# A change to a kernel

A Trainium2 kernel in raw Bass. Each change is traced through the code before it is run; then its result is given, and at the end why.

## The inputs

The reference program's inputs, by name, type and shape:

~~~text
L0_attn_x: float32 [8, 512, 128]
L0_attn_w_qkv: float32 [128, 384]
L0_attn_w_out: float32 [128, 128]
L0_attn_b_out: float32 [128]
L0_ffn_w_gate: float32 [352, 128]
L0_ffn_w_up: float32 [352, 128]
L0_ffn_w_down: float32 [128, 352]
L1_attn_Wq: float32 [128, 128]
L1_attn_bq: float32 [128]
L1_attn_Wk: float32 [128, 128]
L1_attn_bk: float32 [128]
L1_attn_Wv: float32 [128, 128]
L1_attn_bv: float32 [128]
L1_attn_Wo: float32 [128, 128]
L1_attn_bo: float32 [128]
L1_ffn_Wr1: float32 [128, 32]
L1_ffn_br1: float32 [32]
L1_ffn_Wr2: float32 [32, 8]
L1_ffn_br2: float32 [8]
L1_ffn_Ws1: float32 [128, 512]
L1_ffn_bs1: float32 [512]
L1_ffn_Ws2: float32 [512, 128]
L1_ffn_bs2: float32 [128]
L1_ffn_We1: float32 [8, 128, 512]
L1_ffn_be1: float32 [8, 512]
L1_ffn_We2: float32 [8, 512, 128]
L1_ffn_be2: float32 [8, 128]
~~~

## The kernel

This version passes the check below. Parts that the changes do not touch are left out, as marked.

~~~python
import concourse.bass as bass
from concourse import mybir
from concourse.alu_op_type import AluOpType as ALU
from contextlib import ExitStack
FP32 = mybir.dt.float32
BF16 = mybir.dt.bfloat16
I32 = mybir.dt.int32
U32 = mybir.dt.uint32
ACT = mybir.ActivationFunctionType
AX = mybir.AxisListType
P = 128
B, T = 8, 512
NT = T // P
NH, HD = 16, 8
NP = 3
NQK = NP * NP - 1
HALF = NQK * HD
VW = HD + 1
HG = 4
NG = NH // HG
NB = NG // 2
F0 = 352
FC = [(0, 128), (128, 128), (256, 96)]
QB = 16
NE, FE = 9, 512
NX = NE - 1
EC = FE // P
NTILE = (2 * T + NX * (P - 1)) // P
TG = 4
NTG = (NTILE + TG - 1) // TG
NW = 4
WROW = FE + EC + FE
EPS = 1e-5
SCALE = 1.0 / float(HD) ** 0.5
NRING, NACC, NMX = 2, 2, 2
NEX = 3
NPAIR = NH * NT // 2
SLOTS = NG * NT
LEAD = 3
XT_SLOT, QK_SLOT, HT_SLOT = 6, 8, 12
M0_SLOT = 13
M1_TILE = NTILE - 2
COMBINE_SLOT = SLOTS - 3
M0_IN_PROJECTION = 4
M0_STEPS = [2, 2, 2, 2, 2, 2]
M0_TILES = [2, 2]
ROUND = 1.5 * 2.0 ** 30
TWO_ONES = 1.0 + 127 * 2.0 ** -16
def head(g, j):
    return (g // 2 * HG + j) * 2 + g % 2
def main_rows(u):
    return slice(u * HALF, u * HALF + HALF)
def rest_rows(u):
    return slice(HALF - HD, HALF) if u else slice(HALF, HALF + HD)
def max_row(u, a):
    return HALF - HD - 2 + a if u else HALF + HD + a
def score_rows(u):
    return slice(0, P) if u else slice(0, HALF + HD + 2)
class Ring:
    def __init__(self, banks, ahead, turn, last):
        self.banks = banks
        self.uses = {"ahead": ahead, "turn": turn, "last": last}
        self.index = {part: {name: n for n, name in enumerate(names)} for part, names in self.uses.items()}
    def count(self, part, bank, until=None):
        n = len(self.uses[part]) if until is None else until
        return len(range(bank, n, self.banks))
    def at(self, part, it, name):
        n = self.index[part][name]
        bank = n % self.banks
        before = self.count(part, bank, n)
        if part != "ahead":
            before = it * self.count("turn", bank) + (self.count("ahead", bank) + before)
        return bank, before
    def start(self, part, it, bank):
        return 0 if part == "ahead" else it * self.count("turn", bank) + self.count("ahead", bank)
def maxima_of_step(n):
    first = M0_IN_PROJECTION + sum(M0_STEPS[:n])
    return range(first, first + M0_STEPS[n])
def maxima_of_tile(i):
    if i < M1_TILE:
        return [(1, pair) for pair in range(NPAIR * i // M1_TILE, NPAIR * (i + 1) // M1_TILE)]
    first = M0_IN_PROJECTION + sum(M0_STEPS) + sum(M0_TILES[:i - M1_TILE])
    return [(0, first + n) for n in range(M0_TILES[i - M1_TILE])]
def tiles_of_group(g):
    return range(TG * g, min(TG * g + TG, NTILE))
def maxima_of_slot(k):
    first = 2 * (M0_IN_PROJECTION + sum(M0_STEPS) + sum(M0_TILES))
    left, slots = 2 * NPAIR - first, M0_SLOT - 1
    n = [] if k == 0 or k >= M0_SLOT else range(first + left * (k - 1) // slots, first + left * k // slots)
    return [(i // (2 * NT) * 2 + i % 2, i // 2 % NT) for i in n]
def ring_uses():
    def ffn_up(t):
        return [("gate", t), ("up", t)]
    def attention_out(l, after_sums=(), after_oT=(), after_aT=()):
        return [*after_sums, *[("oT", l, t) for t in range(0, NT, 2)], *after_oT, ("aT", l), *after_aT, ("out", l)]
    def turn(last):
# ... lines 97 to 103 left out
        for i in range(NTILE):
            if i == M1_TILE:
                r += ["m1"]
            r += [("Ht", i)]
            if i % TG == TG - 2 and i // TG + 1 < NTG:
                r += [("X", i // TG + 1)]
        for k in range(SLOTS):
# ... lines 111 to 114 left out
    def lead():
        return [("E", 0, k, i) for k in range(LEAD) for i in range(HG // 2)]
# ... lines 117 to 129 left out
    acc = [("pv", 0, n) for n in range(NB)]
    acc += ["o", "mb"] + [("O", g) for g in range(NTG)] + [("pv", 1, n) for n in range(NB)]
    return (Ring(NRING, ahead, turn(False), turn(True)), Ring(NACC, [], acc, acc),
            Ring(NMX, [("M", 0, pair) for pair in range(NPAIR)] + lead(), pairs(False), pairs(True)))
def two_layers(nc, x, w_qkv, w_out0, b_out0, w_gate, w_up, w_down, wqT, wkT, wvT, woT, bq, bk, bv, bo,
               wr1, br1, wr2, br2, w1, b1, w2, b2, wx, scratch, rest, x_sorted, o_sorted, out):
    ring, accs, mxs = ring_uses()
    ctx = ExitStack()
    with ctx:
        def sb(name, shape, dt=FP32):
            return ctx.enter_context(nc.sbuf_tensor(name, shape, dt))
        def sem(name):
            return ctx.enter_context(nc.semaphore(name))
# ... lines 143 to 163 left out
        x_sb = sb("x_sb", [P, NT, P])
        xn = [sb("xn0", [P, NT, P]), sb("xn1", [P, NT, P])]
        xnT = [sb("xnT0", [P, T]), sb("xnT1", [P, T])]
        stats = sb("stats", [P, NT, 6])
# ... lines 168 to 186 left out
        xqT = sb("xqT", [P, T])
        binade = sb("binade", [P, T])
        NQ = T // QB
        amax, qsc, qrs = sb("amax", [P, NQ]), sb("qsc", [P, NQ]), sb("qrs", [P, NQ])
        r1_sb = sb("r1_sb", [32, T])
        lg, lsort, le = sb("lg", [P, NT, 8]), sb("lsort", [P, NT, 8]), sb("le", [P, NT, 8])
        lidx, lidxf = sb("lidx", [P, NT, 8], U32), sb("lidxf", [P, NT, 8])
        gsum, gpair, e2, tg = sb("gsum", [P, NT]), sb("gpair", [P, NT, 2]), sb("e2", [P, NT]), sb("tg", [P, NT, 2])
        wa, wb = sb("wa", [P, NT, 8]), sb("wb", [P, NT, 8])
        chosen, choices = sb("chosen", [P, 2, NT, NX]), sb("choices", [P, NT, NX])
        padded, padded_below, start = sb("padded", [P, NX]), sb("padded_below", [P, NX, NX]), sb("start", [P, NX])
        place, place_b = sb("place", [P, NT, NX]), sb("place_b", [P, NT, NX])
        slot_f, slot = sb("slot_f", [P, 2, NT]), sb("slot", [P, 2, NT], U32)
        starts_by, tile_row = sb("starts_by", [P, NTILE, NX - 1]), sb("tile_row", [P, NTILE])
        wx_row = sb("wx_row", [P, NTILE], U32)
        xs = sb("xs", [P, NTILE, P])
        xsT = sb("xsT", [P, 2, TG * P])
        moe = xs[:, 0:2 * NT, :].rearrange("p (n t) c -> p n t c", n=2)
        w9 = sb("w9", [P, NT, NE])
        w9T = r1_sb[0:NE, :]
        rb = [ctx.enter_context(nc.psum_tensor(f"ring{i}", [P, 512], FP32)) for i in range(NRING)]
        acc = [ctx.enter_context(nc.psum_tensor(f"sums{i}", [P, 512], FP32)) for i in range(NACC)]
        mx = [ctx.enter_context(nc.psum_tensor(f"mx{i}", [P, 2, 512], FP32)) for i in range(NMX)]
        ring_full = [sem(f"ring_full{i}") for i in range(NRING)]
        ring_free = [sem(f"ring_free{i}") for i in range(NRING)]
        acc_free = [sem(f"acc_free{i}") for i in range(NACC)]
        mx_full = [sem(f"mx_full{i}") for i in range(NMX)]
        mx_free = [sem(f"mx_free{i}") for i in range(NMX)]
        weights_in, fp4_in = sem("weights_in"), sem("fp4_in")
        qkv0_in = sem("qkv0_in")
        consts_set, vec_set = sem("consts_set"), sem("vec_set")
        fp4_done, ones_set = sem("fp4_done"), sem("ones_set")
        x_in, x_used = sem("x_in"), sem("x_used")
        var_ready = [sem("var_ready0"), sem("var_ready1")]
        rstd_ready = [sem("rstd_ready0"), sem("rstd_ready1")]
        xn_ready = [sem("xn_ready0"), sem("xn_ready1")]
        res_ready = sem("res_ready")
        qk_split, p3_ready = sem("qk_split"), sem("p3_ready")
        scratch_out = sem("scratch_out")
        stack_in = [[sem(f"stack_in{l}_{hp}") for hp in range(NH // 2)] for l in range(2)]
        rest_in = [sem("rest_in0"), sem("rest_in1")]
        nm_row_in = [sem("nm_row_in0"), sem("nm_row_in1")]
        low_rows_in = sem("low_rows_in")
        pv_done = sem("pv_done")
        xq_ready, h_ready = sem("xq_ready"), sem("h_ready")
        lgd_ready, le_ready, gd_ready, e2_ready = sem("lgd_ready"), sem("le_ready"), sem("gd_ready"), sem("e2_ready")
        w9_ready = sem("w9_ready")
        mb_done, o_done = sem("mb_done"), sem("o_done")
        route_consts, xs_zero = sem("route_consts"), sem("xs_zero")
        choice_ready, slots_ready = sem("choice_ready"), sem("slots_ready")
        xs_out, xs_in = sem("xs_out"), [sem(f"xs_in{g}") for g in range(NTG)]
        wx_in = [sem(f"wx_in{i}") for i in range(NW)]
        tile_done, os_out, moe_in = sem("tile_done"), sem("os_out"), sem("moe_in")
        macc_free = sem("macc_free")
        N_WEIGHT_DMAS, N_FP4_DMAS, N_STORES, N_STACK, N_ROWS = 17, 7, 16 * 8, 16 * 4, 16 * 4
        def wait(eng, s, value):
            if type(value) is not int or value > 0:
                eng.wait_ge(s, value)
        def nth(l, b):
            if l == 0:
                return b * 2 if type(b) is not int or b > 0 else 1
            return b * 2 + 2 if type(b) is int and b == B - 1 else b * 2 + 3
        def read_out(eng, part, it, name):
            bank, before = ring.at(part, it, name)
            eng.wait_ge(ring_free[bank], before + 1)
        def pair_read_out(eng, part, it, name):
            bank, before = mxs.at(part, it, name)
            eng.wait_ge(mx_free[bank], before + 1)
        def sums_read_out(eng, part, it, name):
            bank, before = accs.at(part, it, name)
            eng.wait_ge(acc_free[bank], before + 2)
        def slots_before(l, b):
            return b * (2 * SLOTS) + l * SLOTS
        def ex_buffer(l, k):
            return (2 + k + (1 - l) * SLOTS) % NEX
        block = ctx.enter_context(nc.Block())
        x_rows, out_rows = x.rearrange("b t c -> (b t) c"), out.rearrange("b t c -> (b t) c")
        @block.sync
        def _(sp):
            for dst, src in [(x_sb[:, :, :], None), (wqkv_sb[:, :], w_qkv), (wo_sb[0][:, :], w_out0), (wo_sb[1][:, :], woT),
                             (bo_sb[0][:, :], b_out0.partition_broadcast(P)),
                             (wq1_sb[:, :], wqT), (wk1_sb[:, :], wkT), (wv1_sb[:, :], wvT),
                             (bqk_sb[:, 0:1], bq.rearrange("(p a) -> p a", a=1)),
                             (bqk_sb[:, 1:2], bk.rearrange("(p a) -> p a", a=1)),
                             (bv_sb[:, :], bv.partition_broadcast(P)),
                             (wr1_sb[:, :], wr1), (br1_sb[:, :], br1.rearrange("(p a) -> p a", a=1)),
                             (wr2_sb[:, :], wr2), (br2_sb[:, :], br2.partition_broadcast(P)),
                             (b1_sb[:, :], b1), (b2_sb[:, :], b2)]:
                if src is None:
                    sp.dma_start(dst, x[0].rearrange("(t p) c -> p t c", p=P)).then_inc(x_in, 16)
                elif src is w_qkv:
                    sp.dma_start(dst, src).then_inc(qkv0_in, 16)
                else:
                    sp.dma_start(dst, src).then_inc(weights_in, 16)
            registers = []
            def fixed(value):
                if type(value) is int:
                    return value
                register = sp.alloc_register(f"fixed{len(registers)}")
                registers.append(register)
                sp.reg_mov(register, value)
                return sp.snap(register)
            def x_values(b):
                return fixed(b), fixed(b * T)
            def load_x(values):
                used, row = values
                sp.wait_ge(x_used, used)
                sp.wait_ge(xn_ready[0], used)
                sp.dma_start(x_sb[:, :, :], x_rows[bass.ds(row, T), :].rearrange("(t p) c -> p t c", p=P)).then_inc(x_in, 16)
            def stack_values(l, b):
                return fixed(nth(l, b)), fixed(nth(l, b) * N_STORES)
# ... lines 298 to 319 left out
            def read_out_values(part, it, name):
                bank, before = ring.at(part, it, name)
                return ring_free[bank], fixed(before + 1)
            def load_max_rows(l, values):
                sp.wait_ge(*values)
                max_rows_of(l, 0, NH, nm_row_in[l])
            def max_rows_of(l, first, last, done):
                for a in range(2):
                    for u in range(2):
                        r = max_row(u, a)
                        sp.dma_start(qs[l][r:r + 1, first + u:last:2, :], nm_hl[u:last - first:2, a, :]).then_inc(done, 16)
# ... lines 331 to 363 left out
        def _(pool):
# ... lines 365 to 371 left out
                      allow_small_or_imprecise_dtypes=True).then_inc(consts_set, 1)
            pool.memset(minus_half[:, :], -0.5).then_inc(consts_set, 1)
            pool.wait_ge(consts_set, 5)
            def rstd_of(l, b):
                pool.wait_ge(var_ready[l], b + 1)
                pool.tensor_tensor(rstd[:, :], veps[:, :], minus_half[:, :], ALU.pow).then_inc(rstd_ready[l], 1)
            def residual0(b):
                for t in range(NT):
                    last = pool.tensor_tensor(acc0[:, t, :], x_sb[:, t, :], bo_sb[0][:, :], ALU.add)
                last.then_inc(x_used, 1)
            def residual1(b):
                pool.wait_ge(macc_free, b * 16 + 16)
                for t in range(NT):
                    last = pool.tensor_tensor(macc[:, t, :], x1[:, t, :], bo_sb[1][:, :], ALU.add)
                last.then_inc(res_ready, 1)
            def third_part(l, b):
                pool.wait_ge(qk_split, nth(l, b))
                for m in range(2):
                    last = pool.tensor_tensor(parts[:, 2, m, :], qk_f[:, m, :], parts[:, 1, m, :], ALU.subtract)
                last.then_inc(p3_ready, 1)
            def route_constants():
                pool.memset(ones[:, :], 1.0).then_inc(route_consts, 1)
                pool.memset(earlier[:, :], 1.0).then_inc(route_consts, 1)
                pool.memset(below[:, :, :], 1.0).then_inc(route_consts, 1)
                pool.memset(xs[:, :, :], 0.0).then_inc(route_consts, 1)
                pool.iota(tile_start[:, :], pattern=[[P, NTILE]], base=0, channel_multiplier=0,
                          allow_small_or_imprecise_dtypes=True).then_inc(route_consts, 1)
                pool.iota(row[:, :], pattern=[[0, 1]], base=0, channel_multiplier=1,
                          allow_small_or_imprecise_dtypes=True).then_inc(route_consts, 1)
                pool.wait_ge(route_consts, 6)
                pool.affine_select(out=earlier[:, :], in_=earlier[:, :], compare_op=ALU.is_gt, fill=0.0,
                                   base=0, pattern=[[1, P]], channel_multiplier=-1).then_inc(route_consts, 1)
                pool.affine_select(out=below[:, :, :], in_=below[:, :, :], compare_op=ALU.is_gt, fill=0.0,
                                   base=0, pattern=[[1, NX], [-1, NX]], channel_multiplier=0).then_inc(route_consts, 1)
                pool.dma_start(x_sorted.rearrange("(i p) c -> p i c", p=P), xs[:, :, :]).then_inc(xs_zero, 16)
            def fetch_weights(it, i):
                n = it * NTILE + i
                if n >= NW:
                    pool.wait_ge(tile_done, n - NW + 1)
                pool.indirect_dma_start(wx_sb[n % NW][:, :], None, wx, bass.IndirectOffsetOnAxis(ap=wx_row[:, i:i + 1], axis=0)).then_inc(wx_in[n % NW], 16)
            def store_tiles(part, it, g):
                bank, before = accs.at(part, it, ("O", g))
                pool.wait_ge(acc_free[bank], before + 2)
                tiles = tiles_of_group(g)
                rows = o_sorted[tiles.start * P:tiles.stop * P, :].rearrange("(i p) c -> p i c", p=P)
                pool.dma_start(rows, xs[:, tiles.start:tiles.stop, :]).then_inc(os_out, 16)
            def experts(part, it):
                pool.wait_ge(slots_ready, it + 1)
                for n in range(2):
                    for t in range(NT):
                        pool.indirect_dma_start(x_sorted, bass.IndirectOffsetOnAxis(ap=slot[:, n, t:t + 1], axis=0), xn[1][:, t, :], None).then_inc(xs_out, 16)
                fetch_weights(it, 0)
                fetch_weights(it, 1)
                pool.wait_ge(xs_out, (it + 1) * 16 * 2 * NT)
                for g in range(NTG):
                    tiles = tiles_of_group(g)
                    rows = x_sorted[tiles.start * P:tiles.stop * P, :].rearrange("(i p) c -> p i c", p=P)
                    pool.dma_start(xs[:, tiles.start:tiles.stop, :], rows).then_inc(xs_in[g], 16)
                for i in range(2, NTILE):
                    if i >= 2 * TG and i % TG == 0:
                        store_tiles(part, it, i // TG - 2)
                    fetch_weights(it, i)
                store_tiles(part, it, NTG - 2)
                store_tiles(part, it, NTG - 1)
                pool.wait_ge(os_out, (it + 1) * 16 * NTG)
                for n in range(2):
                    for t in range(NT):
                        pool.indirect_dma_start(moe[:, n, t, :], None, o_sorted, bass.IndirectOffsetOnAxis(ap=slot[:, n, t:t + 1], axis=0)).then_inc(moe_in, 16)
            def store_out(part, it):
                read_out(pool, part, it, ("out", 1))
                pool.dma_start(out_rows[bass.ds(it * T, T), :].rearrange("(t p) c -> p t c", p=P), macc[:, :, :]).then_inc(macc_free, 16)
            def set_ones(l):
                for n, (rows, first, value) in enumerate([(qs[l][0:HALF], 1, 0.0), (ks[l][0:32], 1, 0.0),
                                                          (ks[l][32:HALF], 1, TWO_ONES), (ks[l][HALF:HALF + 32], 0, TWO_ONES)]):
                    pool.memset(rows[:, first:NH:2, :].bitcast(FP32), value).then_inc(ones_set, 1)
                    pool.wait_ge(ones_set, l * 4 + n + 1)
            rstd_of(0, 0)
            pool.wait_ge(rstd_ready[0], 1)
            set_ones(0)
            third_part(0, 0)
            pool.wait_ge(p3_ready, 1)
            set_ones(1)
            route_constants()
            pool.wait_ge(xs_zero, 16)
            pool.wait_ge(weights_in, 16 * N_WEIGHT_DMAS)
            residual0(0)
            for it in range(B - 1):
                rstd_of(0, it + 1)
                third_part(0, it + 1)
                rstd_of(1, it)
                residual0(it + 1)
                residual1(it)
                third_part(1, it)
                experts("turn", it)
                store_out("turn", it)
            rstd_of(1, B - 1)
            residual1(B - 1)
            third_part(1, B - 1)
            experts("last", B - 1)
            store_out("last", B - 1)
            pool.wait_ge(macc_free, 16 * B + 16)
        @block.scalar
        def _(act):
            def from_ring(part, it, name):
                bank, before = ring.at(part, it, name)
                act.wait_ge(ring_full[bank], before + 1)
                return rb[bank], ring_free[bank]
            def copy_out(part, it, name, dst, rows=P, width=T):
                bank, free = from_ring(part, it, name)
                act.copy(dst, bank[0:rows, 0:width]).then_inc(free, 1)
            def values0(part, it):
                bank, free = from_ring(part, it, "v0")
                if part != "ahead":
                    act.wait_ge(pv_done, slots_before(1, it))
                act.copy(vs[0][:, :, :, VW:VW + HD].rearrange("p t h d -> p (t h) d"),
                         bank[:, :].rearrange("p (n d) -> p n d", d=HD)).then_inc(free, 1)
            def gates(part, it, t):
                bank, free = from_ring(part, it, ("gate", t))
                if t >= 2:
                    read_out(act, part, it, ("up", t - 2))
                act.activation(sg[:, t % 2, :], bank[:, 0:F0], ACT.Silu).then_inc(free, 1)
# ... lines 493 to 500 left out
            def ffn_hidden(part, it, chunks):
                for c in chunks:
                    n = FC[c][1]
                    copy_out(part, it, f"hT{c}", hqT[0:n, c, :], rows=n)
            def buffer_free(l, b, k):
                if type(b) is not int or slots_before(l, b) + k >= NEX:
                    act.wait_ge(pv_done, slots_before(l, b) + (k - (NEX - 1)))
            def exponentials(l, part, it, b, k):
                if l == 1 and k == 1:
                    act.wait_ge(o_done, it + 1)
                elif l == 1 and k == 2:
                    act.wait_ge(tile_done, it * NTILE + NTILE)
                elif l == 0 or k >= NEX:
                    buffer_free(l, b, k)
                for i in range(HG // 2):
                    bank, before = mxs.at(part, it, ("E", l, k, i))
                    act.wait_ge(mx_full[bank], before + 1)
                    act.activation(ex[:, ex_buffer(l, k), 2 * i:2 * i + 2, :], mx[bank][:, :, :], ACT.Exp, scale=SCALE).then_inc(mx_free[bank], 1)
            def sorted_tokens(part, it, g):
                copy_out(part, it, ("X", g), xsT[:, g % 2, 0:len(tiles_of_group(g)) * P], width=len(tiles_of_group(g)) * P)
            def tile_silu(part, it, i):
                n = it * NTILE + i
                bank, free = from_ring(part, it, ("Ht", i))
                if n >= TG:
                    act.wait_ge(tile_done, n - TG + 1)
                for c in range(EC):
                    last = act.activation(ex[:, 1, c, i % TG * P:i % TG * P + P], bank[:, c * P:(c + 1) * P], ACT.Silu,
                                          bias=wx_sb[n % NW][:, FE + c:FE + c + 1])
                last.then_inc(free, 1)
            def tiles_out(part, it, g):
                tiles = tiles_of_group(g)
                act.wait_ge(tile_done, it * NTILE + tiles.stop)
                bank = accs.at(part, it, ("O", g))[0]
                act.copy(xs[:, tiles.start:tiles.stop, :].rearrange("p i c -> p (i c)"), acc[bank][:, 0:len(tiles) * P]).then_inc(acc_free[bank], 1)
            def turn(it, part):
                last = part == "last"
                for k in range(LEAD, SLOTS):
                    if k == XT_SLOT + 1 and not last:
                        copy_out(part, it, "xT0", xnT[0][:, :])
                    if k == QK_SLOT + 1 and not last:
                        qk_out(0, part, it, it + 1)
                    if k == HT_SLOT + 1:
                        ffn_hidden(part, it, (0, 1))
                    if k == HT_SLOT + 3:
                        ffn_hidden(part, it, (2,))
                    exponentials(0, part, it, it, k)
                if last:
                    copy_out(part, it, ("aT", 0), attT[:, :])
                    copy_out(part, it, "xT1", xnT[1][:, :])
                else:
                    copy_out(part, it, "xqT", xqT[:, :])
                    values0(part, it)
                    gates(part, it, 0)
                    copy_out(part, it, ("aT", 0), attT[:, :])
                    gates(part, it, 1)
                    gates(part, it, 2)
                    gates(part, it, 3)
                    copy_out(part, it, "xT1", xnT[1][:, :])
                qk_out(1, part, it, it)
                bank, free = from_ring(part, it, "r1")
                act.activation(r1_sb[:, :], bank[0:32, :], ACT.Relu, bias=br1_sb[:, 0:1]).then_inc(free, 1)
                act.wait_ge(pv_done, slots_before(1, it))
                for c in range(EC):
                    bank, free = from_ring(part, it, ("H", c))
                    act.activation(ex[:, 0, c, :], bank[:, :], ACT.Silu, bias=b1_sb[:, c:c + 1]).then_inc(free, 1)
                    if c == 1:
                        act.wait_ge(lgd_ready, it + 1)
                        act.activation(le[:, :, :], le[:, :, :], ACT.Exp).then_inc(le_ready, 1)
                act.wait_ge(gd_ready, it + 1)
                act.activation(e2[:, :], e2[:, :], ACT.Tanh, scale=0.25).then_inc(e2_ready, 1)
                copy_out(part, it, "wT", w9T[:, :], rows=NE)
                sorted_tokens(part, it, 0)
                for i in range(NTILE):
                    tile_silu(part, it, i)
                    if i % TG == TG - 2 and i // TG + 1 < NTG:
                        sorted_tokens(part, it, i // TG + 1)
                    if i % TG == 1 and i >= TG:
                        tiles_out(part, it, i // TG - 1)
                exponentials(1, part, it, it, 0)
                tiles_out(part, it, NTG - 1)
                for k in range(1, SLOTS):
                    exponentials(1, part, it, it, k)
                if not last:
                    exponentials(0, part, it, it + 1, 0)
                    exponentials(0, part, it, it + 1, 1)
                copy_out(part, it, ("aT", 1), attT[:, :])
                if not last:
                    exponentials(0, part, it, it + 1, 2)
            act.wait_ge(consts_set, 1)
            for a, w in ((0, w_gate), (3, w_up)):
                for c, (f, n) in enumerate(FC):
                    act.dma_start(work[0:n, (a + c) * P:(a + c + 1) * P], w[f:f + n, :]).then_inc(fp4_in, 16)
            act.dma_start(work[:, 6 * P:6 * P + F0], w_down).then_inc(fp4_in, 16)
            copy_out("ahead", 0, "xT0", xnT[0][:, :])
            qk_out(0, "ahead", 0, 0)
            values0("ahead", 0)
            for name, dst in (("wg", wgT), ("wu", wuT)):
                copy_out("ahead", 0, name, dst[:, :], width=F0)
            bank, free = from_ring("ahead", 0, "wd")
            act.copy(wdT[:, 0:2, :], bank[:, 0:2 * P].rearrange("p (c n) -> p c n", c=2))
            act.copy(wdT[0:FC[2][1], 2, :], bank[0:FC[2][1], 2 * P:3 * P]).then_inc(free, 1)
            copy_out("ahead", 0, "xqT", xqT[:, :])
            for t in range(NT):
                gates("ahead", 0, t)
            for k in range(LEAD):
                exponentials(0, "ahead", 0, 0, k)
            act.wait_ge(weights_in, 16 * N_WEIGHT_DMAS)
            for it in range(B - 1):
                turn(it, "turn")
            turn(B - 1, "last")
        @block.vector
        def _(dve):
            def from_ring(part, it, name):
                bank, before = ring.at(part, it, name)
                dve.wait_ge(ring_full[bank], before + 1)
                return rb[bank], ring_free[bank]
            def norm_stats(l, b):
                src = x_sb if l == 0 else x1
# ... lines 619 to 625 left out
                dve.drain()
                dve.tensor_scalar(veps[:, :], mv[:, :, 1], EPS, None, ALU.add).then_inc(var_ready[l], 1)
            def norm_apply(l, b):
                src = x_sb if l == 0 else x1
                dve.wait_ge(rstd_ready[l], b + 1)
                for t in range(NT):
                    last = dve.tensor_scalar(xn[l][:, t, :], src[:, t, :], mv[:, t, 0:1], rstd[:, t:t + 1], ALU.subtract, ALU.mult)
                last.then_inc(xn_ready[l], 1)
            def split_qk(l, part, it, b):
# ... lines 635 to 641 left out
            def values1(part, it):
                bank, free = from_ring(part, it, "v1")
                dve.tensor_tensor(vs[1][:, :, :, VW:VW + HD], bank[:, :].rearrange("p (t h d) -> p t h d", t=NT, d=HD),
                                  bv_sb[:, :].rearrange("p (h d) -> p h d", d=HD).unsqueeze(1).broadcast_to([P, NT, NH, HD]),
                                  ALU.add).then_inc(free, 1)
            def quantize(dst, src, n):
# ... lines 648 to 650 left out
                def each(a):
                    return a[:, 0:nb].unsqueeze(2).broadcast_to([P, nb, QB])
# ... lines 653 to 657 left out
                dve.drain()
                dve.tensor_scalar(qrs[:, 0:nb], qrs[:, 0:nb], 1.0 - 2.0 ** -23, None, ALU.mult)
                dve.drain()
                dve.tensor_tensor(d3, s3, each(qrs), ALU.mult)
                dve.drain()
                dve.tensor_scalar(e2d.bitcast(I32), dst.bitcast(I32), 0x7F800000, None, ALU.bitwise_and)
                dve.drain()
                dve.tensor_scalar(e2d, e2d, 1.0, 1.5 * 2.0 ** 22, ALU.max, ALU.mult)
# ... lines 666 to 671 left out
            def quantize_x(b):
                dve.drain()
                quantize(xq[:, :, :].rearrange("p t c -> p (t c)"), xn[0][:, :, :].rearrange("p t c -> p (t c)"), T).then_inc(xq_ready, 1)
            def ffn_up(part, it, t):
                read_out(dve, part, it, ("gate", t))
                bank, free = from_ring(part, it, ("up", t))
                dve.tensor_tensor(h_sb[:, t, :], sg[:, t % 2, :], bank[:, 0:F0], ALU.mult).then_inc(free, 1)
            def ffn_down(part, it, b):
                bank, free = from_ring(part, it, "down")
                dve.wait_ge(x_used, b + 1)
                a = acc0[:, :, :].rearrange("p t c -> p (t c)")
                dve.tensor_tensor(a, a, bank[:, :], ALU.add).then_inc(free, 1)
            def maxima(l, part, it, pair):
                h, t = pair // NT * 2, pair % NT
                bank, before = mxs.at(part, it, ("M", l, pair))
                dve.wait_ge(mx_full[bank], before + 1)
                dve.tensor_reduce(nm[l][:, t, h:h + 2], mx[bank][:, :, :], AX.X, ALU.max, negate=True).then_inc(mx_free[bank], 1)
            def tile_maxima(part, it, h, t):
                bank, free = from_ring(part, it, ("T", h, t))
                dve.tensor_reduce(nm[0][:, t, h:h + 1], bank[:, :], AX.X, ALU.max, negate=True).then_inc(free, 1)
            def max_rows(l, part, it, b):
                if l == 1:
                    dve.wait_ge(nm_row_in[0], b * N_ROWS + N_ROWS)
                else:
                    wait(dve, nm_row_in[1], b * N_ROWS)
                split_rows(part, it, f"m{l}", NH)
            def split_rows(part, it, name, rows):
                bank, free = from_ring(part, it, name)
                dve.tensor_copy(nm_hl[0:rows, 0, :], bank[0:rows, :])
                dve.drain()
                dve.tensor_tensor(nm_hl[0:rows, 1, :], bank[0:rows, :], nm_hl[0:rows, 0, :], ALU.subtract).then_inc(free, 1)
            def sums_out(l, part, it, n):
                dve.wait_ge(pv_done, slots_before(l, it) + (n + 1) * (2 * NT))
                bank = accs.at(part, it, ("pv", l, n))[0]
                dve.tensor_copy(pv_sb[:, n, :], acc[bank][:, :]).then_inc(acc_free[bank], 1)
# ... lines 707 to 715 left out
            def add_projection(l, part, it):
                bank, free = from_ring(part, it, ("out", l))
                res, dst = (acc0, x1) if l == 0 else (macc, macc)
                dve.tensor_tensor(dst[:, :, :].rearrange("p t c -> p (t c)"), res[:, :, :].rearrange("p t c -> p (t c)"),
                                  bank[:, :], ALU.add).then_inc(free, 1)
            def router(part, it):
# ... lines 722 to 727 left out
                dve.drain()
                dve.tensor_tensor(le[:, :, :], lsort[:, :, :], lsort[:, :, 0:1].broadcast_to([P, NT, 8]), ALU.subtract).then_inc(lgd_ready, 1)
            def choose(part, it):
                for t in range(NT):
                    dve.max_index(lidx[:, t, :], lsort[:, t, :], lg[:, t, :])
                dve.drain()
                dve.tensor_copy(lidxf[:, :, :], lidx[:, :, :])
                dve.drain()
                for n in range(2):
                    dve.tensor_tensor(chosen[:, n, :, :], iota8[:, :].unsqueeze(1).broadcast_to([P, NT, NX]),
                                      lidxf[:, :, n:n + 1].broadcast_to([P, NT, NX]), ALU.is_equal)
                dve.drain()
                dve.tensor_tensor(choices[:, :, :], chosen[:, 0, :, :], chosen[:, 1, :, :], ALU.add).then_inc(choice_ready, 1)
            def places(part, it):
                bank, free = from_ring(part, it, "rank")
                n_before, n_all = bank[:, 0:NT * NX].rearrange("p (t e) -> p t e", e=NX), bank[:, NT * NX:(NT + 1) * NX]
                dve.tensor_scalar(padded[:, :], n_all, (P - 1) / 2.0, ROUND, ALU.add, ALU.add)
                dve.drain()
                dve.tensor_scalar(padded[:, :], padded[:, :], ROUND, None, ALU.subtract)
                dve.drain()
                dve.tensor_tensor(padded_below[:, :, :], below[:, :, :], padded[:, :].unsqueeze(1).broadcast_to([P, NX, NX]), ALU.mult)
                dve.drain()
                dve.tensor_reduce(start[:, :], padded_below[:, :, :], AX.X, ALU.add)
                dve.drain()
                dve.tensor_tensor(place[:, :, :], n_before, start[:, :].unsqueeze(1).broadcast_to([P, NT, NX]), ALU.add).then_inc(free, 1)
                dve.tensor_tensor(starts_by[:, :, :], start[:, 1:NX].unsqueeze(1).broadcast_to([P, NTILE, NX - 1]),
                                  tile_start[:, :].unsqueeze(2).broadcast_to([P, NTILE, NX - 1]), ALU.is_le)
                dve.drain()
                dve.tensor_tensor(place_b[:, :, :], place[:, :, :], chosen[:, 0, :, :], ALU.add)
                dve.tensor_reduce(tile_row[:, :], starts_by[:, :, :], AX.X, ALU.add)
                dve.drain()
                dve.tensor_tensor(place[:, :, :], place[:, :, :], chosen[:, 0, :, :], ALU.mult)
                dve.tensor_tensor(place_b[:, :, :], place_b[:, :, :], chosen[:, 1, :, :], ALU.mult)
                dve.tensor_scalar(tile_row[:, :], tile_row[:, :], float(P), row[:, 0:1], ALU.mult, ALU.add)
                dve.drain()
                dve.tensor_reduce(slot_f[:, 0, :], place[:, :, :], AX.X, ALU.add)
                dve.tensor_reduce(slot_f[:, 1, :], place_b[:, :, :], AX.X, ALU.add)
                dve.tensor_copy(wx_row[:, :], tile_row[:, :])
                dve.drain()
                dve.tensor_copy(slot[:, :, :], slot_f[:, :, :]).then_inc(slots_ready, 1)
            def gate_difference(part, it):
                dve.wait_ge(le_ready, it + 1)
                dve.tensor_reduce(gsum[:, :], le[:, :, :], AX.X, ALU.add)
                dve.drain()
                dve.reciprocal(gsum[:, :], gsum[:, :])
                dve.drain()
                dve.tensor_tensor(gpair[:, :, :], le[:, :, 0:2], gsum[:, :].unsqueeze(2).broadcast_to([P, NT, 2]), ALU.mult)
                dve.drain()
                dve.tensor_tensor(e2[:, :], gpair[:, :, 0], gpair[:, :, 1], ALU.subtract).then_inc(gd_ready, 1)
            def router_weights(part, it):
                dve.wait_ge(e2_ready, it + 1)
                dve.tensor_scalar(tg[:, :, 0], e2[:, :], 0.5, 0.5, ALU.mult, ALU.add)
                dve.tensor_scalar(tg[:, :, 1], e2[:, :], -0.5, 0.5, ALU.mult, ALU.add)
                dve.drain()
                for n, dst in ((0, wa), (1, wb)):
                    dve.tensor_tensor(dst[:, :, :], chosen[:, n, :, :], tg[:, :, n:n + 1].broadcast_to([P, NT, NX]), ALU.mult)
                dve.drain()
                dve.tensor_tensor(w9[:, :, 1:NE], wa[:, :, :], wb[:, :, :], ALU.add).then_inc(w9_ready, 1)
            def add_sums(part, it, name):
                dve.drain()
                m = macc[:, :, :].rearrange("p t c -> p (t c)")
                bank = accs.at(part, it, name)[0]
                dve.tensor_tensor(m, m, acc[bank][:, :], ALU.add).then_inc(acc_free[bank], 1)
            def add_shared(part, it):
                dve.wait_ge(res_ready, it + 1)
                dve.wait_ge(o_done, it + 1)
                add_sums(part, it, "o")
            def add_biases(part, it):
                dve.wait_ge(mb_done, it + 1)
                add_sums(part, it, "mb")
            def add_experts(part, it):
                dve.wait_ge(moe_in, (it + 1) * 16 * 2 * NT)
                for n in range(2):
                    dve.drain()
                    for t in range(NT):
                        dve.scalar_tensor_tensor(macc[:, t, :], moe[:, n, t, :], tg[:, t, n:n + 1], macc[:, t, :], ALU.mult, ALU.add)
                dve.drain()
            def turn(part, it):
                last = part == "last"
                def step_maxima(n):
                    for pair in [] if last else maxima_of_step(n):
                        maxima(0, part, it, pair)
                def hidden(t):
                    quantize(h_sb[:, t, :], h_sb[:, t, :], F0).then_inc(h_ready, 1)
                if not last:
                    norm_stats(0, it + 1)
                hidden(0)
                if not last:
                    norm_apply(0, it + 1)
                hidden(1)
                hidden(2)
                hidden(3)
                if not last:
                    split_qk(0, part, it, it + 1)
                    quantize_x(it + 1)
                sums_out(0, part, it, 0)
                ffn_down(part, it, it)
                sums_out(0, part, it, 1)
                attention_out(0, part, it)
                if not last:
                    ffn_up(part, it, 0)
                    maxima(0, part, it, 0)
                    ffn_up(part, it, 1)
                add_projection(0, part, it)
                dve.drain()
                norm_stats(1, it)
                if not last:
                    ffn_up(part, it, 2)
                norm_apply(1, it)
                if not last:
                    ffn_up(part, it, 3)
                if not last:
                    maxima(0, part, it, 1)
                values1(part, it)
                if not last:
                    for pair in range(2, M0_IN_PROJECTION):
                        maxima(0, part, it, pair)
                split_qk(1, part, it, it)
                router(part, it)
                choose(part, it)
                step_maxima(0)
                places(part, it)
                gate_difference(part, it)
                step_maxima(1)
                router_weights(part, it)
                step_maxima(2)
                add_shared(part, it)
                step_maxima(3)
                step_maxima(4)
                step_maxima(5)
                add_biases(part, it)
                for i in range(NTILE):
                    if i == M1_TILE:
                        max_rows(1, part, it, it)
                    for l, pair in maxima_of_tile(i):
                        if l == 1 or not last:
                            maxima(l, part, it, pair)
                for k in range(SLOTS):
                    if not last:
                        if k == M0_SLOT:
                            max_rows(0, part, it, it + 1)
                        for tile in maxima_of_slot(k):
                            tile_maxima(part, it, *tile)
                    if k == 2 * NT:
                        sums_out(1, part, it, 0)
                    if k == COMBINE_SLOT:
                        add_experts(part, it)
                sums_out(1, part, it, 1)
                attention_out(1, part, it)
                add_projection(1, part, it)
            def quantize_weights(n):
                start, width = n * 3 * P, min(3 * P, 6 * P + F0 - n * 3 * P)
                quantize(work[:, start:start + width], work[:, start:start + width], width).then_inc(fp4_done, 1)
            for l in range(2):
                dve.memset(vs[l][:, :, :, :], 0.0)
            dve.drain()
            for l in range(2):
                dve.memset(vs[l][:, :, :, VW + HD:2 * VW], 1.0)
            for bank in range(NACC):
                dve.memset(acc[bank][:, :], 0.0).then_inc(acc_free[bank], 1)
            dve.memset(w9[:, :, 0:1], 1.0).then_inc(vec_set, 1)
            norm_stats(0, 0)
            norm_apply(0, 0)
            dve.wait_ge(fp4_in, 16 * N_FP4_DMAS)
            dve.wait_ge(consts_set, 5)
            quantize_weights(0)
            split_qk(0, "ahead", 0, 0)
            quantize_weights(1)
            quantize_weights(2)
            quantize_x(0)
            for pair in range(2):
                maxima(0, "ahead", 0, pair)
            for t in range(NT):
                ffn_up("ahead", 0, t)
                maxima(0, "ahead", 0, t + 2)
            for pair in range(NT + 2, NPAIR):
# ... lines 904 to 914 left out
        def _(pe):
            def to_ring(part, it, name):
                bank, before = ring.at(part, it, name)
                wait(pe, ring_free[bank], before)
                return rb[bank], ring_full[bank]
            def transpose_tiles(part, it, name, src, cols=P):
                bank, full = to_ring(part, it, name)
                for t in range(NT):
                    last = pe.transpose(bank[0:cols, t * P:(t + 1) * P], src(t), ident[:, :])
                last.then_inc(full, 1)
            def product(part, it, name, lhsT, rhs, rows=P, width=T):
                bank, full = to_ring(part, it, name)
                pe.matmul(bank[0:rows, 0:width], lhsT, rhs, start=True, stop=True).then_inc(full, 1)
            def token_product(part, it, name, src, w, width=P):
                bank, full = to_ring(part, it, name)
                for t in range(NT):
                    last = pe.matmul(bank[:, t * width:(t + 1) * width], src[:, t * P:(t + 1) * P], w, start=True, stop=True)
                last.then_inc(full, 1)
            def norm0(part, it, b):
                pe.wait_ge(xn_ready[0], b + 1)
                transpose_tiles(part, it, "xT0", lambda t: xn[0][:, t, :])
            def qk0(part, it):
                read_out(pe, part, it, "xT0")
                product(part, it, "q0", wqkv_sb[:, 0:P], xnT[0][:, :])
                product(part, it, "k0", wqkv_sb[:, P:2 * P], xnT[0][:, :])
            def v0(part, it):
                token_product(part, it, "v0", xnT[0], wqkv_sb[:, 2 * P:3 * P])
            def quantized_x(part, it, b):
                pe.wait_ge(xq_ready, b + 1)
                transpose_tiles(part, it, "xqT", lambda t: xq[:, t, :])
            def gate(part, it, t):
                if t == 0:
                    read_out(pe, part, it, "xqT")
                product(part, it, ("gate", t), xqT[:, t * P:(t + 1) * P], wgT[:, :], width=F0)
            def up(part, it, t):
                product(part, it, ("up", t), xqT[:, t * P:(t + 1) * P], wuT[:, :], width=F0)
            def ffn_up(part, it, t):
                gate(part, it, t)
                up(part, it, t)
            def ffn_hidden(part, it, chunks):
                pe.wait_ge(h_ready, it * NT + NT)
                for c in chunks:
                    f, n = FC[c]
                    transpose_tiles(part, it, f"hT{c}", lambda t: h_sb[:, t, f:f + n], cols=n)
# ... lines 959 to 966 left out
            def to_pair(part, it, name):
                bank, before = mxs.at(part, it, name)
                wait(pe, mx_free[bank], before)
                return mx[bank], mx_full[bank]
# ... lines 971 to 977 left out
            def products(l, bank, h, t):
                r = main_rows(h % 2)
                return pe.matmul(bank, qs[l][r, h, t * P:(t + 1) * P], ks[l][r, h, :], start=True, stop=True)
            def tile_maxima(part, it, h, t):
                if (h % 2, t) == (0, 0):
                    pe.wait_ge(stack_in[0][h // 2], (it + 2) * N_STACK)
                bank, full = to_ring(part, it, ("T", h, t))
                products(0, bank[:, :], h, t).then_inc(full, 1)
# ... lines 986 to 993 left out
            def first_max_rows(name, first, last_pair):
                for pair in (last_pair - 1, last_pair):
                    pair_read_out(pe, "ahead", 0, ("M", 0, pair))
                transpose_tiles("ahead", 0, name, lambda t: nm[0][:, t, first:first + NH // 2], cols=NH // 2)
            def to_sums(part, it, name):
                bank, before = accs.at(part, it, name)
                pe.wait_ge(acc_free[bank], before + 1)
# ... lines 1001 to 1016 left out
            def scores(l, bank, k, j):
                h, s = head(k // NT, j), k % NT
                r = score_rows(h % 2)
                return pe.matmul(bank, ks[l][r, h, s * P:(s + 1) * P], qs[l][r, h, :], start=True, stop=True)
            def score_pair(l, part, it, k, i):
                bank, full = to_pair(part, it, ("E", l, k, i))
                scores(l, bank[:, 0, :], k, 2 * i)
                scores(l, bank[:, 1, :], k, 2 * i + 1).then_inc(full, 1)
            def slot_scores(l, part, it, k):
                for i in range(HG // 2):
                    score_pair(l, part, it, k, i)
# ... lines 1028 to 1052 left out
            def shared_hidden(part, it, c):
                product(part, it, ("H", c), w1_sb[:, c * P:(c + 1) * P], xnT[1][:, :])
# ... lines 1055 to 1074 left out
            def sorted_tokens(part, it, g):
                pe.wait_ge(xs_in[g], (it + 1) * 16)
                bank, full = to_ring(part, it, ("X", g))
                for i in tiles_of_group(g):
# ... lines 1079 to 1090 left out
            def tile_out(part, it, i):
# ... lines 1092 to 1096 left out
                for c in range(EC):
                    last = pe.matmul(acc[bank][:, i % TG * P:i % TG * P + P], ex[:, 1, c, i % TG * P:i % TG * P + P],
                                     wx_sb[n % NW][:, FE + EC + c * P:FE + EC + (c + 1) * P], start=c == 0, stop=c == EC - 1)
                last.then_inc(tile_done, 1)
            def turn(part, it):
                last_turn = part == "last"
# ... lines 1103 to 1129 left out
                pe.wait_ge(xn_ready[1], it + 1)
                transpose_tiles(part, it, "xT1", lambda t: xn[1][:, t, :])
                for pair in [] if last_turn else range(NT - 1, M0_IN_PROJECTION):
                    maxima(0, part, it, it + 1, pair)
# ... lines 1134 to 1140 left out
                token_product(part, it, "lg", r1_sb, wr2_sb[:, :], width=8)
                def step_maxima(n):
                    for pair in [] if last_turn else maxima_of_step(n):
                        maxima(0, part, it, it + 1, pair)
                shared_hidden(part, it, 1)
                step_maxima(0)
                shared_hidden(part, it, 2)
                shared_hidden(part, it, 3)
                ranks(part, it)
                step_maxima(1)
                shared_out(part, it, 0)
                shared_out(part, it, 1)
                step_maxima(2)
                shared_out(part, it, 2)
                shared_out(part, it, 3)
                step_maxima(3)
                pe.wait_ge(w9_ready, it + 1)
                transpose_tiles(part, it, "wT", lambda t: w9[:, t, :], cols=NE)
                step_maxima(4)
                output_biases(part, it)
                step_maxima(5)
                sorted_tokens(part, it, 0)
                for i in range(NTILE):
# ... lines 1164 to 1167 left out
                    for l, pair in pairs[:2]:
                        maxima(l, part, it, it if l else it + 1, pair)
                    if i % TG == TG - 2 and i // TG + 1 < NTG:
                        sorted_tokens(part, it, i // TG + 1)
                    if i >= 1:
# ... lines 1173 to 1238 left out
def kernel(**inputs):
# ... lines 1240 to 1242 left out
    def a(name):
        return np.asarray(inputs[name])
    arrays = {
# ... lines 1246 to 1253 left out
        "wx": np.concatenate([a("L1_ffn_We1"), a("L1_ffn_be1").reshape(NX, EC, P).transpose(0, 2, 1),
                              a("L1_ffn_We2").reshape(NX, EC, P, P).transpose(0, 2, 1, 3).reshape(NX, P, FE)], axis=2).reshape(NX * P, WROW),
        "b2": np.concatenate([a("L1_ffn_bs2")[None], a("L1_ffn_be2")]),
    }
    arrays = {name: np.ascontiguousarray(v) for name, v in arrays.items()}
    nc = bacc.Bacc("TRN2", target_bir_lowering=False, num_devices=1)
    args = {name: nc.dram_tensor(name, v.shape, FP32, kind="ExternalInput").ap() for name, v in arrays.items()}
    scratch = nc.dram_tensor("scratch", (2, 2, NH, HALF, T), BF16, kind="Internal").ap()
    rest = nc.dram_tensor("rest", (2, 2, NH, HD, T), BF16, kind="Internal").ap()
    out = nc.dram_tensor("out", (B, T, P), FP32, kind="ExternalOutput").ap()
    x_sorted = nc.dram_tensor("x_sorted", (NTILE * P, P), FP32, kind="Internal").ap()
    o_sorted = nc.dram_tensor("o_sorted", (NTILE * P, P), FP32, kind="Internal").ap()
    two_layers(nc, **args, scratch=scratch, rest=rest, x_sorted=x_sorted, o_sorted=o_sorted, out=out)
    r = run_bass_kernel_spmd(nc, [arrays], core_ids=[0])
    return r.results[0]["out"]
~~~

## The check

Each version is built for the chip and then run in the instruction-level simulator with its race detector on. The run must end, and the outputs must be finite and agree with the reference within bounds. A version can fail by a data race, a semaphore race, a deadlock, NaN or inf, wrong values, a read of memory that it has not written, or a refusal by the build. The simulator fills memory that was never written with NaN and refuses most reads of bytes that still belong to an earlier tile.

## Change 1, to the kernel above

~~~diff
--- before.py
+++ after.py
@@ -29,6 +29,7 @@
 TG = 4
 NTG = (NTILE + TG - 1) // TG
 NW = 4
+IN_FLIGHT = 3
 WROW = FE + EC + FE
 EPS = 1e-5
 SCALE = 1.0 / float(HD) ** 0.5
@@ -419,6 +420,8 @@
                 pool.wait_ge(slots_ready, it + 1)
                 for n in range(2):
                     for t in range(NT):
+                        if n * NT + t >= IN_FLIGHT:
+                            pool.wait_ge(xs_out, 16 * (it * 2 * NT + n * NT + t - IN_FLIGHT + 1))
                         pool.indirect_dma_start(x_sorted, bass.IndirectOffsetOnAxis(ap=slot[:, n, t:t + 1], axis=0), xn[1][:, t, :], None).then_inc(xs_out, 16)
                 fetch_weights(it, 0)
                 fetch_weights(it, 1)
@@ -436,6 +439,8 @@
                 pool.wait_ge(os_out, (it + 1) * 16 * NTG)
                 for n in range(2):
                     for t in range(NT):
+                        if n * NT + t >= IN_FLIGHT:
+                            pool.wait_ge(moe_in, 16 * (it * 2 * NT + n * NT + t - IN_FLIGHT + 1))
                         pool.indirect_dma_start(moe[:, n, t, :], None, o_sorted, bass.IndirectOffsetOnAxis(ap=slot[:, n, t:t + 1], axis=0)).then_inc(moe_in, 16)
             def store_out(part, it):
                 read_out(pool, part, it, ("out", 1))
@@ -563,9 +568,8 @@
                 for c in range(EC):
                     bank, free = from_ring(part, it, ("H", c))
                     act.activation(ex[:, 0, c, :], bank[:, :], ACT.Silu, bias=b1_sb[:, c:c + 1]).then_inc(free, 1)
-                    if c == 1:
-                        act.wait_ge(lgd_ready, it + 1)
-                        act.activation(le[:, :, :], le[:, :, :], ACT.Exp).then_inc(le_ready, 1)
+                act.wait_ge(lgd_ready, it + 1)
+                act.activation(le[:, :, :], le[:, :, :], ACT.Exp).then_inc(le_ready, 1)
                 act.wait_ge(gd_ready, it + 1)
                 act.activation(e2[:, :], e2[:, :], ACT.Tanh, scale=0.25).then_inc(e2_ready, 1)
                 copy_out(part, it, "wT", w9T[:, :], rows=NE)
@@ -847,10 +851,10 @@
                 choose(part, it)
                 step_maxima(0)
                 places(part, it)
+                step_maxima(1)
                 gate_difference(part, it)
-                step_maxima(1)
+                step_maxima(2)
                 router_weights(part, it)
-                step_maxima(2)
                 add_shared(part, it)
                 step_maxima(3)
                 step_maxima(4)
~~~

### Trace

1. The hunks in diff order.
 - A new constant, `IN_FLIGHT = 3`.
 - In `experts`, the scatter loop gets Pool waits on `xs_out` for n * NT + t = 3..7, placed before the scatters from `xn[1]` into `x_sorted`.
 - In `experts`, the gather loop gets the same kind of waits on `moe_in`, before the gathers from `o_sorted` into `moe`, which is part of `xs`.
 - On ScalarE, the Exp on `le` moves from after H1 to after H3. It touches `lgd_ready`, `le_ready` and the ring order.
 - On VectorE, `step_maxima(1)` moves ahead of `gate_difference` and `step_maxima(2)` ahead of `router_weights`. They touch `mx`, `nm[0]` and `mx_free`.

2. Scatter waits, values. NT = 4, so there are 8 scatters a turn, each `.then_inc(xs_out, 16)`.
 - it = 0: index 3 waits for 16*(0+3-3+1) = 16, index 4 for 32, index 7 for 80. The total is 128, and the kept wait is `(it + 1) * 16 * 2 * NT` = 128.
 - it = 3: index 3 waits for 16*(24+1) = 400, with 384 the base.
 - it = 7: index 7 waits for 16*(56+5) = 976, and the turn ends at 1024.
 Every awaited value is covered by DMAs already issued on Pool, so none of these waits can hang.

3. Can different increments meet such a wait? At it = 0, index 3, the scatters 0, 1 and 2 are all issued with nothing between them. All three add to `xs_out`, up to 48, and the wait asks for 16. The Trainium skill, on why a DMA increments its semaphore by 16, says that each of the 16 engines posts its own +1 on the software path, and that two DMAs in flight on one semaphore can pass a wait for the first before it has landed. For instance, 10 engines may have finished scatter 0 while 6 increments come from scatter 1. The count is 16 and scatter 0 is incomplete. Issue from the single Pool queue gives no cure, since the same page states that nothing orders DMAs across the engines. Index 4 waits for 32 with scatters 1 to 3 possibly open, so the ambiguity repeats. Nothing printed separates these increments.

4. Does data depend on the early wait? The later full wait at 128 still precedes the reads of `x_sorted`, and no scatter reuses a buffer freed by the partial wait. Values therefore stay right; the wait itself is the fault.

5. Gather waits. `moe_in` gets 16 for each of 8 gathers; it = 0 waits for 16, 32, 48, 64, 80 at indices 3..7. At it = 1, index 3 waits for 144 from a base of 128. The base is settled: VectorE's `add_experts` waits for the whole 128, its later `add_projection` frees ("out", 1), and Pool's `store_out` waits for that through `read_out` before the next turn. Within the turn, however, gathers 0, 1 and 2 are again open together on one semaphore when the wait for 16 is made. This is the same fault, met later. The full wait in `add_experts` keeps the data safe.

6. Comparison with the other printed DMA waits. `fetch_weights` uses `wx_in[n % NW]`, one semaphore per slot; `xs_in[g]` is one per group; `os_out` is awaited at its turn total; `weights_in` at 16 * 17; `fp4_in` at 16 * 7. `macc_free` has one store per turn, with the next behind a round of reads. None has the shape of step 3.

7. The Exp move: does ScalarE at H2 or H3 need VectorE's wait on `le_ready`? PE issues `shared_hidden` 2 and 3 after `step_maxima(0)`, which VectorE serves before `gate_difference`. `ranks` follows H3. VectorE's `places` needs rank, not `le`. ScalarE then meets `lgd_ready`, which is raised in `router`, long before. Between the `lgd_ready` and `le_ready` points no printed VectorE line touches `le`: `choose` uses `lsort`, `lg`, `lidx`. `gate_difference` still waits for `le_ready`. There is no cycle in the printed lines; `ring_uses`, `ranks` and `shared_out` are partly or wholly left out.

8. The maxima moves. PE's order is ranks, step 1, shared_out 0 and 1, step 2, shared_out 2 and 3, step 3, then the wait on `w9_ready`. Steps 1 and 2 on PE precede that wait, so VectorE can take them before `router_weights` raises it. Pairs 6, 7 (step 1) and 8, 9 (step 2) keep their order, so the `mx` bank turns are unchanged. shared_out needs ScalarE's `ex`, whose H activations wait for no VectorE work from these steps. `gate_difference` and `router_weights` keep their drains and waits. This closes, apart from the unseen body of `shared_out`.

9. Weighing. The reorderings hold on the printed lines. The throttle asks a shared DMA semaphore for a partial count with three DMAs open, first on `xs_out` in turn 0 at index 3 and later on `moe_in`. The race is in the code's order on every schedule, though the values would stay correct. The forecast is a semaphore race reported at the `xs_out` wait for 16.

Verdict before the run: it fails with a semaphore race (chance of passing: 8 in 100).

### Result

The version failed with a semaphore race.

~~~text
SemaphoreRace: Pool (I-1059) waits for semaphore $164 xs_out >= 16, which can be met by Pool (I-1050) (incremented it to 16) and also by Pool (I-1056) (incremented it to 48): on hardware the wait may pass after either.
~~~

## Trying a fix

Step 3 found it: Pool's `xs_out` >= 16 can be met by I-1050 (to 16) or I-1056 (to 48). A wait must count every open increment. Waiting for all issued DMAs at indices 3 and 6 keeps the cap of three; step 5's `moe_in` needs the same.

~~~diff
--- before.py
+++ after.py
@@ -421,6 +421,6 @@
                 for n in range(2):
                     for t in range(NT):
-                        if n * NT + t >= IN_FLIGHT:
-                            pool.wait_ge(xs_out, 16 * (it * 2 * NT + n * NT + t - IN_FLIGHT + 1))
+                        if n * NT + t > 0 and (n * NT + t) % IN_FLIGHT == 0:
+                            pool.wait_ge(xs_out, 16 * (it * 2 * NT + n * NT + t))
                         pool.indirect_dma_start(x_sorted, bass.IndirectOffsetOnAxis(ap=slot[:, n, t:t + 1], axis=0), xn[1][:, t, :], None).then_inc(xs_out, 16)
                 fetch_weights(it, 0)
@@ -440,6 +440,6 @@
                 for n in range(2):
                     for t in range(NT):
-                        if n * NT + t >= IN_FLIGHT:
-                            pool.wait_ge(moe_in, 16 * (it * 2 * NT + n * NT + t - IN_FLIGHT + 1))
+                        if n * NT + t > 0 and (n * NT + t) % IN_FLIGHT == 0:
+                            pool.wait_ge(moe_in, 16 * (it * 2 * NT + n * NT + t))
                         pool.indirect_dma_start(moe[:, n, t, :], None, o_sorted, bass.IndirectOffsetOnAxis(ap=slot[:, n, t:t + 1], axis=0)).then_inc(moe_in, 16)
             def store_out(part, it):
~~~

In turn 0 the waits ask for 48 and 96, the full sum of the DMAs issued by then; every later increment is issued after the wait. The turn base of 128 is unchanged, as are the final waits, and no semaphore is added. At most three DMAs stay open. The remaining risk is a fault in the moved Exp or maxima, whose order rests partly on left-out lines of `shared_out` and `ring_uses`; the printed order shows no cycle. Chance of passing: 90 in 100.

The patched version passed the check.

The run confirms that the race is gone and that the patched version passes; it was not run on a chip, and no run tested the `moe_in` hunk alone. The patch adds more order than a window of three: index 3 also waits for 1 and 2, losing that overlap. "A wait must count every open increment" is too strong: one ordered after the counted increments is safe. "At most three DMAs stay open" holds only for `xs_out` and `moe_in`, each counted alone: `fetch_weights` issues two more behind scatters 6 and 7.

## Why change 1 failed

The deciding rule, by the Trainium skill's page on DMA, is that the engines of a DMA finish independently, so a partial count shared by DMAs in flight does not tell which has landed. In the first kernel only the turn's full total was awaited, which needs every scatter. On a chip the early pass would be real, but since that full wait remained, by the printed code it would only loosen the throttle, not spoil data (not run).

The trace in hindsight. The forecast was right, and step 3 decided it. The numbers 400, 976, 1024 and 144 recount correctly, and steps 1 and 2 of the maxima take pairs 6, 7 and 8, 9. Step 5's second fault, on `moe_in`, has the same shape; the message does not reach it, and the patched version lacks it. That version keeps the moved Exp and maxima, so its pass settles for the simulator the doubts of trace steps 7 and 8, which rested partly on the left-out `ring_uses`, `ranks` and `shared_out`. Step 4's view that values stay right is supported by the kept full wait, but the early pass itself was not run.

To carry over. When a change throttles DMAs by waiting for a partial count, check which DMAs can be open on that semaphore at the wait. The wait is safe if every increment that it does not count is ordered after the wait or after the increments that it counts. A later full wait can protect the data, but it does not remove the race at the partial wait.
